# A change to a kernel

A Trainium2 kernel in raw Bass for eight cores. Each change is traced through the code before it is run; then its result is given, and at the end why.

## The reference

~~~python
import numpy as np
import jax
import jax.numpy as jnp
def _softmax(x, axis=-1):
    return jax.nn.softmax(x, axis=axis)
def _gelu(x):
    return jax.nn.gelu(x, approximate=True)
def _silu(x):
    return jax.nn.silu(x)
def _sigmoid(x):
    return jax.nn.sigmoid(x)
def _layernorm(x, axis=-1, eps=1e-5):
    m = jnp.mean(x, axis=axis, keepdims=True)
    v = jnp.var(x, axis=axis, keepdims=True)
    return (x - m) / jnp.sqrt(v + eps)
def _scatter_add(tgt, idx, src, axis=0):
    return tgt.at[idx].add(src)
def _segment_sum(src, seg, n):
    return jax.ops.segment_sum(src, seg, n)
kernel_name = 'mk_seq_preln_d1_jaxref_2048_46e308'
def setup_inputs(seed: int = 0):
    np.random.seed(seed)
    _w = jnp.asarray
    def _L0_attn_setup():
        import jax, jax.numpy as jnp
        import numpy as np
        from jax import lax
        B, N, D = (4, 4096, 2048)
        E = 128
        H = D // E
        CHUNK = 64
        EPS = 1e-06
        def rmsnorm(x, w):
            var = jnp.mean(jnp.square(x), axis=-1, keepdims=True)
            return x * lax.rsqrt(var + EPS) * w
        def chunked_gla(q, v, log_f):
            b, n, h, e = q.shape
            nc = n // CHUNK
            k = 1.0 - jnp.exp(log_f)
            def to_chunks(t):
                return t.reshape(b, nc, CHUNK, h, e).transpose(1, 0, 2, 3, 4)
            qs, ks_, vs, lfs = map(to_chunks, (q, k, v, log_f))
            A = jnp.cumsum(lfs, axis=2)
            mask = jnp.tril(jnp.ones((CHUNK, CHUNK), dtype=bool))
            def step(S, xs):
                qc, kc, vc, Ac = xs
                q_dec = qc * jnp.exp(Ac)
                k_dec = kc * jnp.exp(-Ac)
                scores = jnp.einsum('bthe,bshe->bhts', q_dec, k_dec)
                scores = jnp.where(mask[None, None], scores, 0.0)
                o_intra = jnp.einsum('bhts,bshe->bthe', scores, vc)
                o_inter = jnp.einsum('bthe,bhef->bthf', q_dec, S)
                A_last = Ac[:, -1]
                k_rem = kc * jnp.exp(A_last[:, None] - Ac)
                S_new = jnp.exp(A_last)[..., None] * S + jnp.einsum('bthe,bthf->bhef', k_rem, vc)
                return (S_new, o_intra + o_inter)
            S0 = jnp.zeros((b, h, e, e), dtype=q.dtype)
            _, o = lax.scan(step, S0, (qs, ks_, vs, A))
            return o.transpose(1, 0, 2, 3, 4).reshape(b, n, h, e)
        key = jax.random.key(seed)
        ks = jax.random.split(key, 6)
        std = 0.02
        x = jax.random.normal(ks[0], (B, N, D), dtype=jnp.float32)
        Wq = jax.random.normal(ks[1], (D, D), dtype=jnp.float32) * std
        Wk = jax.random.normal(ks[2], (D, D), dtype=jnp.float32) * std
        Wv = jax.random.normal(ks[3], (D, D), dtype=jnp.float32) * std
        Wo = jax.random.normal(ks[4], (D, D), dtype=jnp.float32) * std
        norm_w = jnp.ones((D,), dtype=jnp.float32)
        return {'x': x, 'Wq': Wq, 'Wk': Wk, 'Wv': Wv, 'Wo': Wo, 'norm_w': norm_w}
    _L0_attn_in = _L0_attn_setup()
    def _L0_ffn_setup():
        import jax, jax.numpy as jnp
        import numpy as np
        B, S, DIM = (2, 2048, 2048)
        INTER = 1024
        E = 8
        K = 2
        N_SHARED = 1
        ROUTE_SCALE = 1.0
        key = jax.random.key(seed)
        ks = jax.random.split(key, 8)
        s_in = 1.0 / np.sqrt(DIM)
        s_hid = 1.0 / np.sqrt(INTER)
        return {'x': jax.random.normal(ks[0], (B, S, DIM), dtype=jnp.float32), 'gate_w': jax.random.normal(ks[1], (E, DIM), dtype=jnp.float32) * s_in, 'w1': jax.random.normal(ks[2], (E, INTER, DIM), dtype=jnp.float32) * s_in, 'w2': jax.random.normal(ks[3], (E, DIM, INTER), dtype=jnp.float32) * s_hid, 'w3': jax.random.normal(ks[4], (E, INTER, DIM), dtype=jnp.float32) * s_in, 'ws1': jax.random.normal(ks[5], (N_SHARED * INTER, DIM), dtype=jnp.float32) * s_in, 'ws2': jax.random.normal(ks[6], (DIM, N_SHARED * INTER), dtype=jnp.float32) * s_hid, 'ws3': jax.random.normal(ks[7], (N_SHARED * INTER, DIM), dtype=jnp.float32) * s_in}
    _L0_ffn_in = _L0_ffn_setup()
    _d = {
        "L0_attn_x": _L0_attn_in["x"],
        "L0_attn_Wq": _L0_attn_in["Wq"],
        "L0_attn_Wk": _L0_attn_in["Wk"],
        "L0_attn_Wv": _L0_attn_in["Wv"],
        "L0_attn_Wo": _L0_attn_in["Wo"],
        "L0_attn_norm_w": _L0_attn_in["norm_w"],
        "L0_ffn_gate_w": _L0_ffn_in["gate_w"],
        "L0_ffn_w1": _L0_ffn_in["w1"],
        "L0_ffn_w2": _L0_ffn_in["w2"],
        "L0_ffn_w3": _L0_ffn_in["w3"],
        "L0_ffn_ws1": _L0_ffn_in["ws1"],
        "L0_ffn_ws2": _L0_ffn_in["ws2"],
        "L0_ffn_ws3": _L0_ffn_in["ws3"],
    }
    _x0 = _d["L0_attn_x"]
    _d["L0_attn_x"] = jax.random.normal(jax.random.fold_in(jax.random.key(seed), 1), (4, 4096, 2048), dtype=_x0.dtype)
    del _x0
    return _d
def reference(L0_attn_x, L0_attn_Wq, L0_attn_Wk, L0_attn_Wv, L0_attn_Wo, L0_attn_norm_w, L0_ffn_gate_w, L0_ffn_w1, L0_ffn_w2, L0_ffn_w3, L0_ffn_ws1, L0_ffn_ws2, L0_ffn_ws3):
    def _L0_attn_ref(x, Wq, Wk, Wv, Wo, norm_w):
        import jax, jax.numpy as jnp
        import numpy as np
        from jax import lax
        B, N, D = (4, 4096, 2048)
        E = 128
        H = D // E
        CHUNK = 64
        EPS = 1e-06
        def rmsnorm(x, w):
            var = jnp.mean(jnp.square(x), axis=-1, keepdims=True)
            return x * lax.rsqrt(var + EPS) * w
        def chunked_gla(q, v, log_f):
            b, n, h, e = q.shape
            nc = n // CHUNK
            k = 1.0 - jnp.exp(log_f)
            def to_chunks(t):
                return t.reshape(b, nc, CHUNK, h, e).transpose(1, 0, 2, 3, 4)
            qs, ks_, vs, lfs = map(to_chunks, (q, k, v, log_f))
            A = jnp.cumsum(lfs, axis=2)
            mask = jnp.tril(jnp.ones((CHUNK, CHUNK), dtype=bool))
            def step(S, xs):
                qc, kc, vc, Ac = xs
                q_dec = qc * jnp.exp(Ac)
                k_dec = kc * jnp.exp(-Ac)
                scores = jnp.einsum('bthe,bshe->bhts', q_dec, k_dec)
                scores = jnp.where(mask[None, None], scores, 0.0)
                o_intra = jnp.einsum('bhts,bshe->bthe', scores, vc)
                o_inter = jnp.einsum('bthe,bhef->bthf', q_dec, S)
                A_last = Ac[:, -1]
                k_rem = kc * jnp.exp(A_last[:, None] - Ac)
                S_new = jnp.exp(A_last)[..., None] * S + jnp.einsum('bthe,bthf->bhef', k_rem, vc)
                return (S_new, o_intra + o_inter)
            S0 = jnp.zeros((b, h, e, e), dtype=q.dtype)
            _, o = lax.scan(step, S0, (qs, ks_, vs, A))
            return o.transpose(1, 0, 2, 3, 4).reshape(b, n, h, e)
        b, n, d = x.shape
        q = jax.nn.silu(x @ Wq.T)
        f = jax.nn.sigmoid(x @ Wk.T)
        log_f = jax.nn.log_sigmoid(f)
        v = x @ Wv.T
        q, v, log_f = (t.reshape(b, n, H, E) for t in (q, v, log_f))
        o = chunked_gla(q, v, log_f)
        o = o.reshape(b, n, d)
        o = rmsnorm(o, norm_w)
        return o @ Wo.T
    def _L0_ffn_ref(x, gate_w, w1, w2, w3, ws1, ws2, ws3):
        import jax, jax.numpy as jnp
        import numpy as np
        B, S, DIM = (2, 2048, 2048)
        INTER = 1024
        E = 8
        K = 2
        N_SHARED = 1
        ROUTE_SCALE = 1.0
        shape = x.shape
        xf = x.reshape(-1, DIM)
        scores = jax.nn.softmax(xf @ gate_w.T, axis=-1)
        weights, idx = jax.lax.top_k(scores, K)
        weights = weights * ROUTE_SCALE
        h = jnp.einsum('td,eid->eti', xf, w1)
        g = jax.nn.silu(h) * jnp.einsum('td,eid->eti', xf, w3)
        eo = jnp.einsum('eti,edi->etd', g, w2)
        comb = jnp.einsum('tke,tk->te', jax.nn.one_hot(idx, E, dtype=xf.dtype), weights)
        y = jnp.einsum('etd,te->td', eo, comb)
        z = jax.nn.silu(xf @ ws1.T) * (xf @ ws3.T) @ ws2.T
        return (y + z).reshape(shape)
    x = L0_attn_x
    x = x + _L0_attn_ref(_layernorm(x, axis=-1), L0_attn_Wq, L0_attn_Wk, L0_attn_Wv, L0_attn_Wo, L0_attn_norm_w)
    x = x + _L0_ffn_ref(_layernorm(x, axis=-1), L0_ffn_gate_w, L0_ffn_w1, L0_ffn_w2, L0_ffn_w3, L0_ffn_ws1, L0_ffn_ws2, L0_ffn_ws3)
    return x
~~~

## The kernel

This version passes the check below. Parts that the changes do not touch are left out, as marked.

~~~python
from collections import deque
import numpy as np
import concourse.bass as bass
import concourse.mybir as mybir
from concourse.bass_utils import run_bass_kernel_spmd
from concourse.alu_op_type import AluOpType as OP
F32 = mybir.dt.float32
BF16 = mybir.dt.bfloat16
I32 = mybir.dt.int32
U32 = mybir.dt.uint32
AF = mybir.ActivationFunctionType
AX = mybir.AxisListType
D = 2048
H = 16
TOK = 2048
PRE = 384
CAP = 640
NX = 8
SLOTS = NX * CAP
EPS_LN = 1e-5
EPS_RMS = 4e-6
FAR = 65536.0
SMALL = 2.0 ** -32
BACK = 2.0 ** 64
SB0 = 16512
BLOCKS = [(8, 8, [(0, 512), (512, 512)])]
BLOCKS += [(e, CAP // 128, [(0, 256), (256, CAP - 256)]) for e in range(NX)]
BLOCKS += [(8, 8, [(0, 512), (512, 512)])]
NB = len(BLOCKS)
# ... lines 30 to 45 stand in the diff
AUSE = [ABUF[:_a].count(ABUF[_a]) for _a in range(24)]
MIXES = ((), (0,), (1, 2), (3,), (4, 5), (6,), (7, 8), (9,))
QH = [(0, 0), (1, 0), (0, 1), (1, 1), (0, 2), (1, 2), (2, 0), (2, 1), (2, 2), (3, 0), (3, 1), (3, 2),
      (4, 0), (4, 1), (0, 3), (4, 2)]
for _h in range(3, H):
    QH += [(1, _h), (2, _h), (3, _h)] + ([(0, _h + 1)] if _h + 1 < H else []) + [(4, _h)]
NG = len(QH)
SLOT = {qh: g for g, qh in enumerate(QH)}
NT = [4 if q else 3 for q, h in QH]
NS = [4 if q in (1, 2, 3) else 3 for q, h in QH]
ON, PH, TC = [], [], []
_at = {}
_on = _tc = 0
for _g, (_q, _h) in enumerate(QH):
    PH.append(_at.get(_h))
    TC.append(_tc)
    _tc += NS[_g]
    _on += 1 if _q else 0
    ON.append(_on)
    _at[_h] = _g
VAT = {0: [(0, 0, 0), (0, 0, 1)], 1: [(0, 1, 0), (0, 1, 1)], 2: [(1, 0, 0), (1, 0, 1)], 3: [(1, 1, 0), (1, 1, 1)],
       5: [(0, 2, 0), (0, 2, 1)], 6: [(1, 2, 0)], 7: [(1, 2, 1)], 8: [(0, 3, 0), (0, 3, 1)],
       9: [(1, 3, 0)], 10: [(1, 3, 1)], 11: [(0, 4, 0), (0, 4, 1)], 12: [(1, 4, 0)], 13: [(1, 4, 1)]}
_rest = [(j, b, a) for j in range(2, 8) for b in range(5) for a in range(2)]
for _g in range(15, NG):
# ... lines 71 to 74 left out
VN = {u: i for i, u in enumerate(VU)}
# ... lines 76 to 96 left out
for _i, _c in enumerate(COPIES):
    COPY_AT[COPY0 + _i * (SLOT[2, 15] - COPY0) // len(COPIES)].append(_c)
# ... lines 99 to 116 left out
class Kernel:
    def __init__(self):
# ... lines 119 to 139 left out
        at = lambda n, s, dt, o: nc.alloc_sbuf_tensor_at(n, s, dt, offset=SB0 + o)
# ... lines 141 to 148 left out
        self.v = [at("v%d" % i, [128, 19, 256], BF16, p) for i, p in enumerate((143360, 161280))]
        self.wv = [at("wv%d" % i, [128, 4096], BF16, p) for i, p in enumerate((153088, 122880))]
# ... lines 151 to 170 left out
        self.iden = at("iden", [128, 128], BF16, o)
# ... lines 172 to 179 left out
        self.G = at("G", [128, 2, 4], F32, o + 3488)
        self.ql = at("ql", [128, 2, 16], F32, o + 5088)
        self.st1 = at("st1", [128, 24], F32, o + 3584)
        self.st2 = at("st2", [128, 24], F32, o + 3712)
        self.mv2 = at("mv2", [128, 4], F32, o + 3808)
        self.lg = at("lg", [128, 8], F32, o + 3872)
        self.mx = at("mx", [128, 8], F32, o + 3904)
        self.ix = at("ix", [128, 8], U32, o + 3936)
        self.ex = at("ex", [128, 8], F32, o + 3968)
        self.rt = at("rt", [128, 16], F32, o + 4000)
        self.m12 = at("m12", [128, 2, 8], F32, o + 4064)
        self.mr = at("mr", [128, 2, 8], F32, o + 4128)
        self.sel = at("sel", [128, 8], BF16, o + 4192)
        self.cnt = at("cnt", [128, 8], F32, o + 4224)
        self.r8 = at("r8", [128, 8], F32, o + 4256)
        self.idx = at("idx", [128, 16, 2], I32, o + 4288)
        self.wts = at("wts", [128, 16, 2], F32, o + 4416)
        self.cov = at("cov", [128, 16, 8], F32, o + 4544)
        self.flag = at("flag", [128, 8], I32, o + 5056)
        self.Gs = at("Gs", [128, 2, 4], F32, o + 5216)
        self.wide = at("wide", [128, 8], I32, o + 5408)
        self.mvp = at("mvp", [128, NX1, 4], F32, o + 5440)
        self.rcol = at("rcol", [128, 32], F32, o + 5248)
        self.g0 = [at("g0_%d" % i, [128, 8, 512], BF16, p) for i, p in enumerate((114688, 122880))]
        self.xg = [at("xg%d" % i, [128, 16, CAP], BF16, 20480 * i) for i in range(2)]
# ... lines 205 to 210 stand in the diff
        gg = [at("gg%d" % i, [128, D], BF16, p)
              for i, p in enumerate((16384, 36864, 57344, 114688, 118784, 61440))]
        self.gg = [gg[0:2], gg[2:4], gg[4:6]]
        self.acc = [self.y1[0], self.y1[1]]
        self.acc += [at("acc%d" % (2 + i), [128, D], F32, p)
                     for i, p in enumerate((172032, 180224, 188416, 196608, 0, 8192, 40960, 49152))]
        ring = [163840, 167936] + [65536 + 4096 * i for i in range(12)] + [135168, 139264, 159744]
        self.wr = [at("wr%d" % i, [128, D], BF16, p) for i, p in enumerate(ring)]
        self.fx = at("fx", [128, 4, D], BF16, 0)
        self.f13 = [at("f13_%d" % i, [128, D], BF16, 16384 + 4096 * i) for i in range(2)]
        self.f2 = [at("f2_%d" % i, [128, D], BF16, 24576 + 4096 * i) for i in range(8)]
        self.fg = at("fg", [128, 8, 512], BF16, 57344)
        self.fs = at("fs", [128, 512], BF16, 65536)
        self.fo = at("fo", [128, D], F32, 66560)
        self.ps = nc.alloc_psum_tensor("ps", [128, 8, 512], F32)
        self.CONSTS = [0.25, -0.5, EPS_LN, EPS_RMS]
        for i, val in enumerate(self.CONSTS):
            nc.const_aps.register(F32, float(val), self.cst[:, i:i + 1])
        sem = nc.alloc_semaphore
        self.d_cst = sem("d_cst")
        self.d_xp = [sem("d_xp%d" % i) for i in range(NSTG)]
        self.d_wk = [sem("d_wk%d" % i) for i in range(3)]
        self.d_wq = [sem("d_wq%d" % i) for i in range(3)]
        self.d_wv = [[sem("d_wv%d_%d" % (i, j)) for j in range(2)] for i in range(2)]
# ... lines 235 to 243 left out
        self.d_eo = [sem("d_eo%d" % i) for i in range(2)]
# ... lines 245 to 247 left out
        self.d_wr = [sem("d_wr%d" % i) for i in range(NRING)]
# ... lines 249 to 301 left out
        self.t_y = sem("t_y")
# ... lines 303 to 307 left out
        self.a_eo = sem("a_eo")
        self.v_eo = sem("v_eo")
        self.v_z = sem("v_z")
        self.v_cmb = sem("v_cmb")
# ... lines 312 to 324 left out
        self.bank = {}
# ... lines 326 to 328 left out
    def halves(self, t, off, step, nt):
        return self.part(t, off, [[65, nt], [step, 2], [1, 64]])
    def groups(self, t, off, nt):
        return self.part(t, off, [[520, 2], [65, nt], [1, 64]])
    def tiles(self, t, nt):
        return self.part(t, 0, [[128, nt], [64, 2], [1, 64]])
    def pbf(self, b):
        return self.ps[:, b, :].bitcast(BF16)
    def take(self, t, key, freed):
        b, cond = self.banks.popleft()
        if cond:
            t.wait_ge(cond[0], cond[1])
        self.banks.append((b, freed))
        self.bank[key] = b
        return b
    def pe_ln(self, t, L):
        q, i = ln_tile(L)
        t.wait_ge(self.v_xn1, L + 1)
        for hf in range(2):
            b = self.take(t, ("ln", L, hf), (self.a_ln, 2 * L + hf + 1))
            for k in range(8):
                ins = t.transpose(self.pbf(b)[:, k * 128:(k + 1) * 128],
                                  self.xp[L % NSTG][:, (8 * hf + k) * 128:(8 * hf + k + 1) * 128],
                                  self.iden[:, :])
# ... lines 353 to 355 left out
    def pe_k(self, t, g):
# ... lines 357 to 360 left out
        b = self.take(t, ("k", g), (self.a_th1, g + 1))
# ... lines 362 to 376 left out
    def pe_v(self, t, u):
# ... lines 378 to 382 left out
        b = self.take(t, ("v", n), (self.a_v, n + 1))
# ... lines 384 to 395 left out
    def pe_wo(self, t, n, dg, f0=0, f1=16):
        if f0 == 0:
            t.wait_ge(self.a_sq, own(SLOT[n // 4 + 1, 15]))
            self.take(t, ("wo", n, dg), (self.v_y1, 4 * n + dg + 1))
        b = self.bank["wo", n, dg]
# ... lines 401 to 409 left out
    def pe_x2(self, t, n, take):
        t.wait_ge(self.v_xn2, n + 1)
        for hf in range(2):
            b = take(t, ("x2", n, hf), (self.a_x2, 2 * n + hf + 1))
            for k in range(8):
                ins = t.transpose(self.pbf(b)[:, k * 128:(k + 1) * 128],
                                  self.xn2[n % 3][:, (8 * hf + k) * 128:(8 * hf + k + 1) * 128],
                                  self.iden[:, :])
            ins.then_inc(self.t_x2, 1)
    def pe_gate(self, t, n, take):
        t.wait_ge(self.a_x2, 2 * n + 2)
        b = take(t, ("gate", n), (self.v_lg, n + 1))
# ... lines 422 to 425 left out
    def pe_rank(self, t, n, take):
        t.wait_ge(self.v_sel, n + 1)
        b = take(t, ("rank", n), (self.v_cnt, n + 1))
# ... lines 429 to 431 left out
    def pe_left(self, t, step, take):
        if step == 1:
            self.pe_gate(t, 14, take)
        elif step == 2:
            self.pe_x2(t, 15, take)
        elif step == 3:
            self.pe_rank(t, 14, take)
            self.pe_gate(t, 15, take)
        elif step == 6:
            self.pe_rank(t, 15, take)
# ... lines 442 to 451 left out
    def pe_kt(self, t, g):
        t.wait_ge(self.v_kd, g + 1)
        b = self.take(t, ("kT", g), (self.a_kT, g + 1))
        for i in range(NS[g]):
            ins = t.transpose(self.pbf(b)[:, i * 128:(i + 1) * 128],
                              self.kd[:, i * 128:(i + 1) * 128], self.iden[:, :])
# ... lines 458 to 489 left out
    def pe_program(self, t):
# ... lines 491 to 542 left out
        for n in range(16):
            for dg in range(4):
# ... lines 545 to 551 left out
                if dg == 0 and n >= 2:
                    self.pe_gate(t, n - 2, self.take)
                if dg == 3 and n >= 2:
                    self.pe_rank(t, n - 2, self.take)
                if dg == 3 and n >= 1:
                    self.pe_x2(t, n - 1, self.take)
# ... lines 558 to 560 left out
        with t.If(r > CAP):
            self.pe_general(t)
    def pe_xg(self, t, e):
        for j in range(5):
            n = 5 * e + j
            t.wait_ge(self.d_xst[j], 16 * (e + 1))
            for hf in range(2):
                b = self.take(t, ("xg", n, hf), (self.v_xg if hf else self.a_xg, n + 1))
                for k in range(8):
                    ins = t.transpose(self.pbf(b)[:, k * 128:(k + 1) * 128],
                                      self.xst[j][:, (8 * hf + k) * 128:(8 * hf + k + 1) * 128],
                                      self.iden[:, :])
            ins.then_inc(self.t_xg, 1)
    def pe_ffn(self, t):
        self.banks.appendleft((7, (self.a_rc, 2)))
        for b in range(NB):
            self.pe_hidden(t, b, BLOCKS[b][2])
            if b == 0:
                t.wait_ge(self.v_flag, 1)
                count = []
                one = t.to_reg(1)
                self.cols = [t.shape_register(e) for e in range(NX)]
                for e in range(NX):
                    width = t.value_load(self.wide[0:1, e:e + 1], min_val=NARROW, max_val=CAP - 256)
                    count.append(width)
                    t.move_shape([self.cols[e]], [[(one, width), (one, one), (one, one), (one, one)]])
            if b < NX:
                self.pe_xg(t, b)
            self.pe_down(t, b)
# ... lines 590 to 599 stand in the diff
            t.wait_ge(self.v_xg, 5 * b)
        for ic in range(8):
            for wh in range(2):
                c = 24 * b + 2 * ic + wh
                t.wait_ge(self.d_wr[c % NRING], 16 * (c // NRING + 1))
                for s, (off, w) in enumerate(splits):
                    n = HN[b, ic, s]
                    if b == 0 and ic == 0 and wh == 0:
                        t.wait_ge(self.a_x2, 8 * (s + 1))
                    if b == NB - 1 and ic == 0 and wh == 0:
                        t.wait_ge(self.d_s3x[s], 64)
                    bk = self.take(t, (wh, b, ic, s), (self.v_g, n) if wh else (self.a_sil, n))
                    if s and 0 < b < NB - 1:
                        self.pe_tail(t, b, c, wh, bk)
                        continue
                    for k in range(16):
                        if b == 0:
                            rhs = self.s0x[s][:, :, k * 128:(k + 1) * 128]
                        elif b < NB - 1:
                            rhs = self.xg[(b - 1) % 2][:, k, off:off + w]
                        else:
                            rhs = self.s3x[s][:, :, k * 128:(k + 1) * 128]
                        ins = t.matmul(self.ps[:, bk, 0:w], self.wr[c % NRING][:, k * 128:(k + 1) * 128], rhs,
                                       start=(k == 0), stop=(k == 15))
                    ins.then_inc(self.t_u3 if wh else self.t_h, 1)
            if b == 0 and ic < 3:
                for step in LATE[ic]:
                    self.pe_left(t, step, self.take)
    def pe_tail(self, t, b, c, wh, bk):
        cols = self.cols[b - 1]
        for k in range(16):
            ins = t.matmul(self.ps[:, bk, 0:CAP - 256].shape_from_register(cols),
                           self.wr[c % NRING][:, k * 128:(k + 1) * 128],
                           self.xg[(b - 1) % 2][:, k, 256:CAP].shape_from_register(cols),
                           start=(k == 0), stop=(k == 15))
        ins.then_inc(self.t_u3 if wh else self.t_h, 1)
    def pe_down(self, t, b):
        nt, splits = BLOCKS[b][1], BLOCKS[b][2]
        t.wait_ge(self.v_g, HN[b, 7, len(splits) - 1])
# ... lines 639 to 645 stand in the diff
        n = YN[b, tt, dg]
# ... lines 647 to 656 stand in the diff
            if 0 < b < NB - 1:
                lhs = self.gb[:, ic, tt * 128:(tt + 1) * 128]
            else:
                lhs = (self.g3 if b else self.g0)[tt // 4][:, ic, (tt % 4) * 128:(tt % 4 + 1) * 128]
# ... lines 661 to 676 stand in the diff
        n = 0
        for e in range(NX):
            for blk in range(4):
                u = 4 * e + blk
                t.wait_ge(self.f_x, 64 * (u + 1))
                for ic in range(8):
                    t.wait_ge(self.f_w13, 32 * (8 * u + ic + 1))
                    if 8 * u + ic:
                        t.wait_ge(self.f_gd, 8 * u + ic)
                    for wh in range(2):
                        for k in range(16):
                            ins = t.matmul(ps[:, wh, :], self.f13[wh][:, k * 128:(k + 1) * 128],
                                           self.fx[:, :, k * 128:(k + 1) * 128],
                                           start=(k == 0), stop=(k == 15))
                    ins.then_inc(self.f_h, 1)
                t.wait_ge(self.f_w2, 128 * (u + 1))
                t.wait_ge(self.f_gd, 8 * (u + 1))
                for tt in range(4):
                    if n:
                        t.wait_ge(self.f_add, n)
                    for dg in range(4):
                        for ic in range(8):
                            ins = t.matmul(ps[:, 4 + dg, :], self.fg[:, ic, tt * 128:(tt + 1) * 128],
                                           self.f2[ic][:, dg * 512:(dg + 1) * 512],
                                           start=(ic == 0), stop=(ic == 7))
                    ins.then_inc(self.f_y, 1)
                    n += 1
    def act_ln(self, a, L):
        q, i = ln_tile(L)
        for hf in range(2):
            a.wait_ge(self.t_ln, 2 * L + hf + 1)
            b = self.bank["ln", L, hf]
            a.copy(self.x_of(q)[:, 8 * hf:8 * hf + 8, i * 128:(i + 1) * 128],
                   self.pbf(b).rearrange("p (k t) -> p k t", t=128)).then_inc(self.a_ln, 1)
# ... lines 711 to 732 left out
    def act_v(self, a, u):
# ... lines 734 to 742 left out
        a.copy(self.v[j % 2][:, r:r + m, :],
               self.ps[:, self.bank["v", n], 0:256 * m].rearrange("p (i e) -> p i e", e=256)
# ... lines 745 to 753 left out
    def act_th1(self, a, g):
# ... lines 755 to 760 left out
        a.activation(self.th[:, 0:w], self.ps[:, self.bank["k", g], 0:w], AF.Tanh,
# ... lines 762 to 779 left out
    def act_x2(self, a, n):
# ... lines 781 to 783 left out
        for hf in range(2):
            a.wait_ge(self.t_x2, 2 * n + hf + 1)
            a.copy(self.x2_of(n)[:, 1024 * hf:1024 * (hf + 1)],
                   self.pbf(self.bank["x2", n, hf])).then_inc(self.a_x2, 1)
# ... lines 788 to 793 left out
    def act_kt(self, a, g):
# ... lines 795 to 798 left out
        a.copy(self.kT[:, 0:w], self.pbf(self.bank["kT", g])[:, 0:w]).then_inc(self.a_kT, 1)
# ... lines 800 to 815 left out
    def act_program(self, a):
# ... lines 817 to 874 left out
        with a.If(r > CAP):
            a.wait_ge(self.f_go, 1)
            for n in range(8 * 4 * NX):
                a.wait_ge(self.f_h, n + 1)
                if n:
                    a.wait_ge(self.f_gd, n)
                a.activation(self.fs[:, :], self.ps[:, 0, :], AF.Silu).then_inc(self.f_sil, 1)
    def act_ffn(self, a):
        for b, (e, nt, splits) in enumerate(BLOCKS):
            for ic in range(8):
                for s, (off, w) in enumerate(splits):
                    n = HN[b, ic, s]
                    a.wait_ge(self.t_h, n)
                    if n > 2:
                        a.wait_ge(self.v_g, n - 2)
                    a.activation(self.sil[n % 2][:, 0:w], self.ps[:, self.bank[0, b, ic, s], 0:w],
                                 AF.Silu).then_inc(self.a_sil, 1)
                if b == 0 and ic == 0:
                    self.act_x2(a, 15)
                if b == 0 and ic < 2:
                    self.act_ex(a, 14 + ic)
            if b < NX:
                for j in range(5):
                    n = 5 * b + j
                    a.wait_ge(self.t_xg, n + 1)
                    a.copy(self.xg[b % 2][:, 0:8, j * 128:(j + 1) * 128],
# ... lines 901 to 914 stand in the diff
            v.wait_ge(self.v_ag1, L)
        for j in range(4):
            ins = v.bn_stats(self.st1[:, 6 * j:6 * j + 6], self.xp[L % NSTG][:, 512 * j:512 * (j + 1)])
        ins.then_inc(self.v_tmp, 1)
        self.nv_tmp += 1
        v.wait_ge(self.v_tmp, self.nv_tmp)
        v.bn_aggr(self.mvp[:, L, 0:2], self.st1[:, :]).then_inc(self.v_ag1, 1)
    def dve_norm(self, v, L):
        v.wait_ge(self.a_rs1, L + 1)
        src = self.xp[L % NSTG]
        v.tensor_scalar(src[:, :], src[:, :], self.mvp[:, L, 0:1], self.mvp[:, L, 3:4],
                        OP.subtract, OP.mult).then_inc(self.v_xn1, 1)
    def dve_gates(self, v, g):
        v.wait_ge(self.a_w, g + 1)
        f = self.groups(self.AB, 1, NT[g])
        w = self.groups(self.AB, 261, NT[g])
        v.tensor_scalar(f, f, 0.5, 0.5, OP.mult, OP.add)
        v.tensor_single_scalar(w, w, 1.0, OP.add).then_inc(self.v_f2, 1)
    def dve_chain(self, v, g):
        nt = NT[g]
        v.wait_ge(self.v_f2, g + 1)
        if g and own(g - 1):
            v.wait_ge(self.v_qt, own(g - 1))
        w = 780 + 65 * nt
# ... lines 939 to 945 left out
        v.tensor_tensor(self.tiles(self.kd, nt), self.halves(self.FW, 0, 781, nt),
                        self.halves(self.FW, 1, 779, nt), OP.subtract).then_inc(self.v_kd, 1)
    def dve_G(self, v, g):
        q, h = QH[g]
        nt = NT[g]
        Gt = self.G[:, g % 2, :]
        first = self.part(self.FW, 64, [[65, nt]])
        end = self.part(self.FW, 520 + 64, [[65, nt]])
# ... lines 954 to 960 left out
        ins = v.scalar_tensor_tensor(Gt[:, 1:nt], end[:, 0:nt - 1], BACK, first[:, 1:nt], OP.mult, OP.mult)
        if q < 4:
            ins = v.tensor_copy(self.ql[:, (q + 1) % 2, h:h + 1], end[:, nt - 1:nt])
        ins.then_inc(self.v_G, 1)
        if q:
            v.wait_ge(self.v_G, g + 1)
            v.tensor_scalar(self.Gs[:, g % 2, 0:nt], Gt[:, 0:nt], BACK, None, OP.mult).then_inc(self.v_Gs, 1)
# ... lines 968 to 1018 left out
    def dve_lg(self, v, n):
# ... lines 1020 to 1022 left out
        v.tensor_copy(self.lg[:, :], self.ps[:, self.bank["gate", n], 0:8]).then_inc(self.v_lg, 1)
# ... lines 1024 to 1044 left out
    def dve_rank(self, v, n):
        b = self.bank["rank", n]
# ... lines 1047 to 1053 left out
    def dve_place(self, v, n):
# ... lines 1055 to 1065 left out
        v.tensor_scalar(rt[:, 6:8], rt[:, 4:6], float(CAP), None, OP.is_ge)
        v.tensor_scalar(rt[:, 10:12], self.ex[:, 0:2], rt[:, 8:9], None, OP.mult)
        v.scalar_tensor_tensor(rt[:, 12:14], rt[:, 2:4], float(CAP), rt[:, 4:6], OP.mult,
# ... lines 1069 to 1080 left out
        ins = v.scalar_tensor_tensor(self.cov[:, n, :], self.m12[:, 1, :], rt[:, 15:16], self.mr[:, 0, :],
                                     OP.mult, OP.add)
        if n == 15:
# ... lines 1084 to 1090 left out
            v.tensor_scalar(self.wide[:, :], self.r8[:, :], float(CAP - 256), None, OP.min)
# ... lines 1092 to 1097 left out
    def dve_wo(self, v):
        v.wait_ge(self.a_rc, 1)
        for n in range(16):
# ... lines 1101 to 1104 left out
            for dg in range(4):
# ... lines 1106 to 1108 left out
                v.scalar_tensor_tensor(y[:, sl], self.ps[:, self.bank["wo", n, dg], :],
# ... lines 1110 to 1126 left out
    def dve_consts(self, v):
        for i, val in enumerate(self.CONSTS):
# ... lines 1129 to 1134 left out
        v.tensor_single_scalar(self.iden[:, :], self.xrow[:, :], 0.0, OP.is_equal)
# ... lines 1136 to 1147 left out
    def dve_program(self, v):
# ... lines 1149 to 1182 left out
        with v.If(r > CAP):
# ... lines 1184 to 1196 left out
    def dve_ffn(self, v):
        for b, (e, nt, splits) in enumerate(BLOCKS):
            for ic in range(8):
                for s, (off, w) in enumerate(splits):
# ... lines 1201 to 1203 left out
                    dst = (self.gb[:, ic, off:off + w] if 0 < b < NB - 1
                           else (self.g3 if b else self.g0)[s][:, ic, :])
                    v.tensor_tensor(dst, self.sil[n % 2][:, 0:w], self.ps[:, self.bank[1, b, ic, s], 0:w],
                                    OP.mult).then_inc(self.v_g, 1)
                if b == 0 and ic < 3:
                    if ic:
                        self.dve_rank(v, 13 + ic)
                    if ic < 2:
                        self.dve_lg(v, 14 + ic)
                    for step in LATE[ic]:
                        self.dve_left(v, step)
                if b == NB - 1:
                    for T in MIXES[ic]:
                        self.dve_mix(v, T)
            if b < NX:
                for j in range(5):
                    n = 5 * b + j
                    v.wait_ge(self.t_xg, n + 1)
                    v.tensor_copy(self.xg[b % 2][:, 8:16, j * 128:(j + 1) * 128],
                                  self.pbf(self.bank["xg", n, 1]).rearrange("p (k t) -> p k t", t=128)
                                  ).then_inc(self.v_xg, 1)
            if b == 0:
                for tt in range(nt):
                    y = self.acc[ABUF[tt]]
                    v.wait_ge(self.d_acc[ABUF[tt]], 16 * (AUSE[tt] + 1))
                    for dg in range(4):
                        sl = slice(dg * 512, (dg + 1) * 512)
                        v.wait_ge(self.t_y, YN[b, tt, dg])
# ... lines 1232 to 1245 stand in the diff
                    y = self.acc[ABUF[T + 8]]
                    if T < 14:
                        self.dve_mix(v, T + 2)
                    v.wait_ge(self.v_mix, T + 1)
                    for dg in range(4):
                        sl = slice(dg * 512, (dg + 1) * 512)
                        v.wait_ge(self.t_y, YN[b, tt, dg])
                        v.tensor_tensor(y[:, sl], self.ps[:, self.bank["y", b, tt, dg], :], y[:, sl],
                                        OP.add).then_inc(self.v_cmb, 1)
    def dve_general(self, v):
        v.wait_ge(self.f_go, 1)
        n = 0
        for e in range(NX):
            for blk in range(4):
                u = 4 * e + blk
                for ic in range(8):
                    v.wait_ge(self.f_sil, 8 * u + ic + 1)
                    if n:
                        v.wait_ge(self.f_y, n)
                    v.tensor_tensor(self.fg[:, ic, :], self.fs[:, :], self.ps[:, 1, :],
                                    OP.mult).then_inc(self.f_gd, 1)
                for tt in range(4):
                    v.wait_ge(self.f_y, n + 1)
                    v.wait_ge(self.f_ld, 16 * (n + 1))
                    for dg in range(4):
                        sl = slice(dg * 512, (dg + 1) * 512)
                        ins = v.scalar_tensor_tensor(self.fo[:, sl], self.ps[:, 4 + dg, :],
                                                     self.cov[:, 4 * blk + tt, e:e + 1], self.fo[:, sl],
# ... lines 1274 to 1284 left out
    def pool_wv(self, p, j):
# ... lines 1286 to 1289 left out
        for hf in range(2):
            p.dma_start(self.wv[w][:, 2048 * hf:2048 * (hf + 1)],
                        self.wv_t[j, :, 2048 * hf:2048 * (hf + 1)]).then_inc(self.d_wv[w][hf], 16)
# ... lines 1293 to 1314 left out
    def pool_gather(self, p, T):
        if T < 3:
            for i in range(2):
                p.wait_ge(self.d_eo[i], 16 * 20)
            p.wait_ge(self.d_x2, 16 * 16)
            p.wait_ge(self.t_gate, 16)
        else:
            p.wait_ge(self.v_mix, T - 2)
        for c in range(2):
            p.indirect_dma_start(self.gg[T % 3][c][:, :], None, self.eo[:, :],
                                 bass.IndirectOffsetOnAxis(self.idx[:, T, c:c + 1].bitcast(U32), 0),
                                 bounds_check=self.limit, oob_is_err=False).then_inc(self.d_gg[T % 3], 16)
    def pool_chunk(self, p, c):
        b, j = c // 24, c % 24
        e = BLOCKS[b][0]
        if c == 0:
            p.wait_ge(self.t_o, 64)
            p.wait_ge(self.d_cp, 16 * len(COPIES))
        elif c == 2:
            p.wait_ge(self.t_wo, 64)
        elif c == 14:
            for i in range(3):
                p.wait_ge(self.d_sc[i], 32 * len(range(i, 16, 3)))
            p.wait_ge(self.t_x2, 32)
        elif c == 16:
            p.wait_ge(self.d_x2, 16 * 16)
            p.wait_ge(self.t_gate, 16)
        elif c >= NRING:
            o, i = (c - NRING) // 24, (c - NRING) % 24
# ... lines 1344 to 1350 stand in the diff
        self.limit = p.to_reg(SLOTS - 1)
        p.iota(self.xrow[:, :], [[-1, 128]], channel_multiplier=1,
               allow_small_or_imprecise_dtypes=True).then_inc(self.p_iota, 1)
        p.iota(self.iota8[:, :], [[1, 8]], channel_multiplier=0,
               allow_small_or_imprecise_dtypes=True).then_inc(self.p_iota, 1)
        for L in range(7):
            self.pool_x(p, L)
        self.pool_wk(p, 0)
        self.pool_wq(p, 0)
        self.pool_wv(p, 0)
        self.pool_x(p, 7)
        self.pool_wk(p, 1)
        self.pool_x(p, 8)
        self.pool_wv(p, 1)
        self.pool_wq(p, 1)
        p.dma_start(self.nw[:, :], self.nw_t[:, :]).then_inc(self.d_cst, 16)
        p.dma_start(self.gw[:, :], self.gw_t[:, :]).then_inc(self.d_cst, 16)
        self.pool_x(p, 9)
        self.pool_x(p, 10)
        self.pool_wk(p, 2)
        self.pool_x(p, 11)
        self.pool_wq(p, 2)
        for L in range(12, NX1):
            self.pool_x(p, L)
        for g, (q, h) in enumerate(QH):
# ... lines 1376 to 1394 left out
        for c in range(14, 24 * NB):
            if c == 24 * NB - 6:
                for T in range(3):
                    self.pool_gather(p, T)
            if c == 24 * NB - 2:
# ... lines 1400 to 1405 left out
        with p.If(r > CAP):
# ... lines 1407 to 1443 left out
    def sp_acc(self, s, a):
# ... lines 1445 to 1454 left out
        else:
            s.wait_ge(self.t_u3, HN[NB - 1, 7, 1])
# ... lines 1457 to 1459 left out
    def sp_out(self, s, a):
# ... lines 1461 to 1465 left out
        else:
            if T < 8:
                s.wait_ge(self.v_mix, T + 1)
            else:
                s.wait_ge(self.v_cmb, 4 * (T - 7))
            dst = self.out
        s.dma_start(dst[T * 128:(T + 1) * 128, :], self.acc[b][:, :]).then_inc(self.d_out[b], 16)
    def sp_last(self, s):
        for dg in range(4):
            sl = slice(dg * 512, (dg + 1) * 512)
            s.wait_ge(self.v_cmb, 29 + dg)
            s.dma_start(self.out[15 * 128:16 * 128, sl], self.acc[ABUF[23]][:, sl]).then_inc(
                self.d_out[ABUF[23]], 16)
    def sp_xst(self, s, e, j):
# ... lines 1480 to 1485 left out
        r = e * CAP + j * 128
        s.dma_start(self.xst[j][:, :], self.xs[r:r + 128, :]).then_inc(self.d_xst[j], 16)
    def sp_program(self, s):
# ... lines 1489 to 1497 left out
        self.sp_wo(s, 2)
        self.sp_wo(s, 3)
        for n in range(16):
            self.sp_y1(s, n)
            if n + 2 < 16:
                self.sp_x(s, n + 2)
            if n:
                self.sp_x2(s, n - 1)
        self.sp_x2(s, 15)
        self.sp_acc(s, 0)
        self.sp_acc(s, 1)
        for j in range(5):
            self.sp_xst(s, 0, j)
        for a in range(2, 5):
            self.sp_acc(s, a)
        for a in range(8):
            self.sp_out(s, a)
            if a + 5 < 8:
                self.sp_acc(s, a + 5)
            if a < 5:
                self.sp_xst(s, 1, a)
        for e in range(NX):
            if 1 <= e < NX - 1:
                for j in range(5):
# ... lines 1522 to 1529 stand in the diff
                    s.wait_ge(self.t_u3, HN[7, 7, 1])
                    s.wait_ge(self.d_x2, 16 * 16)
                    s.dma_start(self.s3x[0][:, tt, :], self.x2d[8 + tt, :, :]).then_inc(self.d_s3x[0], 16)
                if e == 2:
                    self.sp_acc(s, 8 + tt)
            if e == 6:
                s.wait_ge(self.t_xg, 40)
                for tt in range(4):
                    s.dma_start(self.s3x[1][:, tt, :], self.x2d[12 + tt, :, :]).then_inc(self.d_s3x[1], 16)
        self.sp_acc(s, 13)
        for a in range(8, 23):
            self.sp_out(s, a)
            if a < 14:
                self.sp_acc(s, a + 6)
            if a == 15:
                for i in range(20, 24):
                    self.sp_acc(s, i)
        self.sp_last(s)
        for i in range(9):
            s.wait_ge(self.d_out[i], 16 * ABUF.count(i))
        s.wait_ge(self.d_out[9], 64)
        s.wait_ge(self.v_flag, 1)
        r = s.value_load(self.flag[0:1, 0:1])
        with s.If(r > CAP):
            s.wait_ge(self.t_y, YN[NB - 1, 7, 3])
            s.nop().then_inc(self.f_go, 1)
            n = 0
            for e in range(NX):
                for blk in range(4):
# ... lines 1559 to 1563 left out
                    for tt in range(4):
                        T = 4 * blk + tt
# ... lines 1566 to 1630 left out
~~~

## The check

Each version is built for the chip and then run in the instruction-level simulator with its race detector on. The run must end, and the outputs must be finite and agree with the reference within bounds. A version can fail by a data race, a semaphore race, a deadlock, NaN or inf, wrong values, a read of memory that it has not written, or a refusal by the build. The simulator fills memory that was never written with NaN and refuses most reads of bytes that still belong to an earlier tile.

## Change 1, to the kernel above

~~~diff
--- before.py
+++ after.py
@@ -30,16 +30,25 @@
 NARROW = 128
 HN = {}
 YN = {}
+EN = {}
 _h = _y = 0
 for _b, (_e, _nt, _sp) in enumerate(BLOCKS):
     for _ic in range(8):
         for _s in range(len(_sp)):
             _h += 1
             HN[_b, _ic, _s] = _h
-    for _t in range(_nt):
+    for _t in ((0, 1, 2, 4, 3) if _nt == 5 else range(_nt)):
         for _d in range(4):
             _y += 1
             YN[_b, _t, _d] = _y
+    if _nt == 5:
+        for _d in range(2):
+            _y += 1
+            YN[_b, 5, _d] = _y
+        for _i, _t in enumerate((0, 1, 2, 4, 3, 5)):
+            for _d in range(2 if _t < 5 else 1):
+                EN[_b, _t, _d] = 11 * (_b - 1) + 2 * _i + _d + 1
+    YN[_b] = YN[_b, 3 if _nt == 5 else _nt - 1, 3]
 NRING = 17
 NACC = 10
 ABUF = [0, 1, 2, 3, 4, 0, 1, 2] + [3, 4, 0, 1, 2, 5] + [3, 4, 0, 1, 2, 5] + [6, 7, 8, 9]
@@ -205,6 +214,7 @@
         self.xst = [at("xst%d" % i, [128, D], BF16, 40960 + 4096 * i) for i in range(5)]
         self.gb = at("gb", [128, 8, CAP], BF16, 114688)
         self.eos = [at("eos%d" % i, [128, D], BF16, p) for i, p in enumerate((124928, 131072))]
+        self.yT = at("yT", [128, D], BF16, 61440)
         self.sil = [at("sil%d" % i, [128, 512], BF16, o + 1024 + 1024 * i) for i in range(2)]
         self.s3x = [at("s3x%d" % i, [128, 4, D], BF16, p) for i, p in enumerate((0, 40960))]
         self.g3 = [at("g3_%d" % i, [128, 8, 512], BF16, p) for i, p in enumerate((20480, 28672))]
@@ -590,10 +600,18 @@
             if 0 < b < NB - 1:
                 banks = deque(self.banks)
                 with t.If(count[b - 1] > 256):
-                    self.pe_fifth(t, b, True)
+                    t.move_shape([self.cols[b - 1]],
+                                 [[(one, count[b - 1] - 256), (one, one), (one, one), (one, one)]])
+                    self.pe_yt(t, b, True)
+                    for dg in range(4):
+                        self.pe_y(t, b, 3, dg)
+                    self.pe_back(t, b, True)
                 self.banks = banks
                 with t.Else():
-                    self.pe_fifth(t, b, False)
+                    self.pe_yt(t, b, False)
+                    for dg in range(4):
+                        self.pe_y(t, b, 3, dg)
+                    self.pe_back(t, b, False)
     def pe_hidden(self, t, b, splits):
         if 0 < b < NB - 1:
             t.wait_ge(self.a_xg, 5 * b)
@@ -639,7 +657,7 @@
         for ic in range(8):
             c = 24 * b + 16 + ic
             t.wait_ge(self.d_wr[c % NRING], 16 * (c // NRING + 1))
-        for tt in range(4 if nt == 5 else nt):
+        for tt in range(3 if nt == 5 else nt):
             for dg in range(4):
                 self.pe_y(t, b, tt, dg)
     def pe_y(self, t, b, tt, dg):
@@ -647,10 +665,10 @@
         if b == 0:
             freed = (self.v_z, n)
         elif b < NB - 1:
-            m = (b - 1) * 10 + tt * 2 + dg // 2 + 1
+            m = EN[b, tt, dg // 2]
             freed = (self.v_eo, m) if dg % 2 else (self.a_eo, m)
         else:
-            freed = (self.v_cmb, n - YN[NB - 2, CAP // 128 - 1, 3])
+            freed = (self.v_cmb, n - YN[NB - 2, 5, 1])
         bk = self.take(t, ("y", b, tt, dg), freed)
         for ic in range(8):
             c = 24 * b + 16 + ic
@@ -661,16 +679,38 @@
             ins = t.matmul(self.ps[:, bk, :], lhs, self.wr[c % NRING][:, dg * 512:(dg + 1) * 512],
                            start=(ic == 0), stop=(ic == 7))
         ins.then_inc(self.t_y, 1)
-    def pe_fifth(self, t, b, some):
+    def pe_yt(self, t, b, some):
+        cols = self.cols[b - 1]
         for dg in range(4):
-            if some:
-                self.pe_y(t, b, 4, dg)
+            m = EN[b, 4, dg // 2]
+            bk = self.take(t, ("y", b, 4, dg), (self.v_eo, m) if dg % 2 else (self.a_eo, m))
+            if not some:
+                t.matmul(self.ps[:, bk, 0:8], self.gb[:, 0, 0:128], self.wr[(24 * b + 16) % NRING][:, 0:8],
+                         start=True, stop=True).then_inc(self.t_y, 1)
                 continue
-            m = (b - 1) * 10 + 8 + dg // 2 + 1
-            bk = self.take(t, ("y", b, 4, dg), (self.v_eo, m) if dg % 2 else (self.a_eo, m))
-            c = 24 * b + 16
-            t.matmul(self.ps[:, bk, 0:8], self.gb[:, 0, 0:128], self.wr[c % NRING][:, 0:8],
-                     start=True, stop=True).then_inc(self.t_y, 1)
+            for f in range(4 * dg, 4 * dg + 4):
+                for ic in range(8):
+                    c = 24 * b + 16 + ic
+                    ins = t.matmul(self.ps[:, bk, f % 4 * 128:(f % 4 + 1) * 128].shape_from_register(cols),
+                                   self.wr[c % NRING][:, f * 128:(f + 1) * 128],
+                                   self.gb[:, ic, 512:CAP].shape_from_register(cols),
+                                   start=(ic == 0), stop=(ic == 7))
+            ins.then_inc(self.t_y, 1)
+    def pe_back(self, t, b, some):
+        t.wait_ge(self.a_eo, EN[b, 4, 1])
+        t.wait_ge(self.v_eo, EN[b, 4, 1])
+        for hf in range(2):
+            m = EN[b, 5, 0]
+            bk = self.take(t, ("y", b, 5, hf), (self.v_eo, m) if hf else (self.a_eo, m))
+            if not some:
+                t.matmul(self.ps[:, bk, :], self.iden[:, :], self.gb[:, 0, 0:512],
+                         start=True, stop=True).then_inc(self.t_y, 1)
+                continue
+            for k in range(8):
+                f = 8 * hf + k
+                ins = t.transpose(self.pbf(bk)[:, k * 128:(k + 1) * 128], self.yT[:, f * 128:(f + 1) * 128],
+                                  self.iden[:, :])
+            ins.then_inc(self.t_y, 1)
     def pe_general(self, t):
         ps = self.ps
         t.wait_ge(self.f_go, 1)
@@ -901,14 +941,18 @@
                            self.pbf(self.bank["xg", n, 0]).rearrange("p (k t) -> p k t", t=128)
                            ).then_inc(self.a_xg, 1)
             if 0 < b < NB - 1:
-                for tt in range(nt):
+                for tt in (0, 1, 2, 4, 3):
                     m = (b - 1) * 5 + tt
-                    if m >= 2:
+                    if m >= 2 and tt < 4:
                         a.wait_ge(self.d_eo[m % 2], 16 * (m // 2))
                     for dg in (0, 2):
                         a.wait_ge(self.t_y, YN[b, tt, dg])
-                        a.copy(self.eos[m % 2][:, dg * 512:(dg + 1) * 512],
+                        a.copy((self.eos[m % 2] if tt < 4 else self.yT)[:, dg * 512:(dg + 1) * 512],
                                self.ps[:, self.bank["y", b, tt, dg], :]).then_inc(self.a_eo, 1)
+                m = (b - 1) * 5 + 4
+                a.wait_ge(self.d_eo[m % 2], 16 * (m // 2))
+                a.wait_ge(self.t_y, YN[b, 5, 0])
+                a.copy(self.eos[m % 2][:, 0:1024], self.pbf(self.bank["y", b, 5, 0])).then_inc(self.a_eo, 1)
     def dve_stats(self, v, L):
         v.wait_ge(self.d_xp[L % NSTG], 16 * (L // NSTG + 1))
         if L:
@@ -1232,14 +1276,19 @@
                         v.tensor_tensor(y[:, sl], self.ps[:, self.bank["y", b, tt, dg], :], y[:, sl],
                                         OP.add).then_inc(self.v_z, 1)
             elif b < NB - 1:
-                for tt in range(nt):
+                for tt in (0, 1, 2, 4, 3):
                     m = (b - 1) * 5 + tt
-                    if m >= 2:
+                    if m >= 2 and tt < 4:
                         v.wait_ge(self.d_eo[m % 2], 16 * (m // 2))
                     for dg in (1, 3):
                         v.wait_ge(self.t_y, YN[b, tt, dg])
-                        v.tensor_copy(self.eos[m % 2][:, dg * 512:(dg + 1) * 512],
+                        v.tensor_copy((self.eos[m % 2] if tt < 4 else self.yT)[:, dg * 512:(dg + 1) * 512],
                                       self.ps[:, self.bank["y", b, tt, dg], :]).then_inc(self.v_eo, 1)
+                m = (b - 1) * 5 + 4
+                v.wait_ge(self.d_eo[m % 2], 16 * (m // 2))
+                v.wait_ge(self.t_y, YN[b, 5, 1])
+                v.tensor_copy(self.eos[m % 2][:, 1024:D],
+                              self.pbf(self.bank["y", b, 5, 1])).then_inc(self.v_eo, 1)
             else:
                 for tt in range(nt):
                     T = 8 + tt
@@ -1344,7 +1393,7 @@
             if i < 16:
                 p.wait_ge(self.t_u3, HN[o, i // 2, len(BLOCKS[o][2]) - 1])
             else:
-                p.wait_ge(self.t_y, YN[o, BLOCKS[o][1] - 1, 3])
+                p.wait_ge(self.t_y, YN[o])
         src = self.wcb[CPY[e, j], :, :] if (e, j) in CPY else self.w_block(e, j)
         p.dma_start(self.wr[c % NRING][:, :], src).then_inc(self.d_wr[c % NRING], 16)
     def pool_program(self, p):
@@ -1522,8 +1571,9 @@
                     self.sp_xst(s, e + 1, j)
             for tt in range(5):
                 m = 5 * e + tt
-                s.wait_ge(self.a_eo, 2 * (m + 1))
-                s.wait_ge(self.v_eo, 2 * (m + 1))
+                done = EN[e + 1, tt, 1] if tt < 4 else EN[e + 1, 5, 0]
+                s.wait_ge(self.a_eo, done)
+                s.wait_ge(self.v_eo, done)
                 r = e * CAP + tt * 128
                 s.dma_start(self.eo[r:r + 128, :], self.eos[m % 2][:, :]).then_inc(self.d_eo[m % 2], 16)
                 if e == 6 and tt < 4:
~~~

### Trace

**Step 1. Inventory.**
- Constants: new `EN`; `YN` order for five-tile blocks becomes 0,1,2,4,3, then two entries for tile 5; `YN[_b]` is the last w2 read.
- `__init__`: `yT`, 4096 bytes at 61440.
- `pe_ffn`: in `If`, a `move_shape`, then `pe_yt`, tile 3, `pe_back`; `Else` mirrors them.
- `pe_down`: tiles 0 to 2 only.
- `pe_y`: freeing values come from `EN`; the last block subtracts `YN[NB - 2, 5, 1]`.
- `pe_yt`, `pe_back`: transposed fifth tile, then PE transposes back.
- `act_ffn`, `dve_ffn`: order 0,1,2,4,3; tile 4 goes to `yT`; one extra copy into `eos`.
- `pool_chunk`: w2 release waits `YN[o]`.
- `sp_program`: store waits use `EN`.

**Step 2. Do the counts of t_y agree?** Block 0 ends at 32. In block 1, tiles 0,1,2 give 33..44, tile 4 gives 45..48, tile 3 gives 49..52, tile 5 gives 53,54. PE issues 12 in `pe_down`, then 4, 4 and 2 in either branch. Block 5 starts after 32+4*22=120, and block 8 ends at 208. The last block frees with `n - 208`, so its first is `v_cmb` 1 and its last 32, which fits `29 + dg` in `sp_last`. Both branches increment ten times, so the count does not depend on the token count.

**Step 3. a_eo and v_eo.** In block 1 tiles 0,1,2,4,3 take 1-2, 3-4, 5-6, 7-8, 9-10, and tile 5 takes 11. ACT copies dg 0 and 2 of each in that order, then hf 0: eleven. DVE copies dg 1 and 3, then hf 1: eleven. Block 8 ends at 88. SP waits 2, 4, 6, 10, 11 for tiles 0..4, each at or after both copies of that tile. The counts hold.

**Step 4. Are the eos buffers reused safely?** `m` for block 1 is 0..4. Tile 4 no longer waits when it goes to `yT`. Its final copy waits `d_eo[m % 2], 16 * (m // 2)`: m=4 needs two stores on `d_eo[0]`, m=0 and m=2. Tile 3 (m=3) needs one on `d_eo[1]`, m=1. Block 2 tile 0 (m=5) needs two on `d_eo[1]`, m=1 and m=3. At m=39 it is 19 stores. SP stores in m order, so each parity count names exactly the earlier stores, and a wait never meets a partial later increment because a later store of the same parity needs this copy first.

**Step 5. Banks.** Eight banks rotate. The ten takes after tile 2 are yt 0..3, tile 3 0..3, back 0..1. yt 0 reuses the bank of tile 1 dg 0 (`a_eo` 3). Tile 3 dg 0 reuses tile 2 dg 0. back 0 reuses yt 0, freed by `a_eo` 7; back 1 reuses yt 1, freed by `v_eo` 7. `pe_back` already waits both for 8. The next block's first takes reuse yt 2 and yt 3, freed at 8. `self.banks = banks` restores the snapshot, and both branches append identical conditions. No PE write meets a reader in one bank.

**Step 6. Can this wait in a circle?** `pe_back` needs ACT and DVE to reach 8. Those need tile 2's copy, which waits the store of m-2, which needs tile 0's copies. Nothing before 8 needs tile 3 or tile 5. ACT's tile 3 needs the store of tile 1 only. SP at e=6 waits `HN[7, 7, 1]`, already passed by PE before block 7's outputs. `pool_chunk` needs the 20th t_y of the block, given before `pe_back`, and `pe_back` needs no chunk. There is no cycle.

**Step 7. Arithmetic of the fifth tile.** Stationary `wr[...][:, f * 128:(f + 1) * 128]` is [128 inter, 128 features]; moving is `gb[:, ic, 512:CAP]`, tokens. The output is feature by token at bank columns `f % 4 * 128`. dg 0 holds f=0..3, dg 3 holds 12..15. Copied to `yT[:, dg * 512...]`, f lands at f*128. The transpose gives token by feature at k*128; hf 0 fills `eos[:, 0:1024]`, hf 1 the rest. Correct.

Four groups share one bank, each with `start`. The Trainium skill's PSUM page says `first_mm` clears bits of the whole bank but not data. Each group ends before the next starts, so no partial sum is lost. Widths: `count > 256` leaves 1..128 columns, tokens 512 and up, all filled by `pe_tail`. The shape register is last used by this block's hidden phase, so rewriting it harms nobody. Whether the builder objects to the range of `count[b - 1] - 256` is not shown; inside the `If` it is positive.

**Step 8. Do unwritten PSUM columns bring NaN?** The copy reads all 512 columns, of which up to 127 per group are stale. Banks were filled earlier, by block 0's 512-wide outputs. A stale bf16 pair read as fp32 takes its exponent from a finite bf16. A stale token column stays in its own token's row after the transpose, and rows beyond the expert's count are not gathered.

The opposite view is riskier: fp32 words read as bf16 may decode to NaN in their low halves. In the `Else` branch `pe_back` writes all 512 columns with `self.iden[:, :]` times `gb[:, 0, 0:512]`; bf16 values carried exactly in fp32 have zero low halves, so `pbf` reads finite values. In the `If` branch eight transposes fill all 1024 slots in even runs. Closed by full coverage in both.

**Step 9. Who else owns 61440..65536?** `xst[4]` ends at 61440 and the ring begins at 65536. `s3x[1]` ends at 57344. `gg[5]` is the same range, gathered for T=2 first; `pool_gather` waits `16 * 20` on both `d_eo`, hence `v_eo` 88, hence the last transpose of `yT`. `fg` belongs to the general path, after the output. Earlier-phase tenants stand partly in omitted lines; but chunks 0, 14 and 16 wait for `d_cp`, `d_sc` and `d_x2`, and PE needs those chunks in block 0, before the first `yT` write.

**Step 10. yT between engines.** PE waits `a_eo` and `v_eo` for `EN[b, 4, 1]`, so all four column quarters are written. Rewrite in block b+1 follows a wait on `YN[b + 1, 4, dg]`, later than the transposes; the Trainium skill states that MATMULs complete in program order. Both directions are ordered.

**Step 11. Ring and gb.** The last read of a w2 chunk is tile 3 dg 3, which is `YN[o]`. `pe_back` in `Else` reads `gb`; the next writer of `gb` multiplies a PSUM result of block b+1's hidden phase, issued later on PE. The exact waits are in omitted lines 1201 to 1203, but the wait on PE that this data dependence needs also covers the earlier read. The gather over `gb` bytes is behind `d_eo` as well.

**Step 12. Weighing.** No fault was found in counts, banks, layout or lifetimes. The riskiest new access is the bf16 reading of the bank after `pe_back` when the fifth tile is empty, closed by the identity matmul over all 512 columns; next is `yT` under the gathers, closed by the `d_eo` waits. What remains is the builder's treatment of the subtracted register value and unseen users of the old numbering. The forecast is a pass.

Verdict before the run: it passes the check (chance of passing: 87 in 100).

### Result

The version passed the check. It also gave the right result on a Trainium2 chip.

## Why change 1 passed

A near version produced NaN or inf:

~~~text
NonfiniteError: ps has 205 nan elements, 0.156402587890625%
~~~

From that version to this one:

~~~diff
--- before.py
+++ after.py
@@ -606,5 +606,5 @@
                     for dg in range(4):
                         self.pe_y(t, b, 3, dg)
-                    self.pe_back(t, b, 8)
+                    self.pe_back(t, b, True)
                 self.banks = banks
                 with t.Else():
@@ -612,5 +612,5 @@
                     for dg in range(4):
                         self.pe_y(t, b, 3, dg)
-                    self.pe_back(t, b, 1)
+                    self.pe_back(t, b, False)
     def pe_hidden(self, t, b, splits):
         if 0 < b < NB - 1:
@@ -697,5 +697,5 @@
                                    start=(ic == 0), stop=(ic == 7))
             ins.then_inc(self.t_y, 1)
-    def pe_back(self, t, b, n):
+    def pe_back(self, t, b, some):
         t.wait_ge(self.a_eo, EN[b, 4, 1])
         t.wait_ge(self.v_eo, EN[b, 4, 1])
@@ -703,5 +703,9 @@
             m = EN[b, 5, 0]
             bk = self.take(t, ("y", b, 5, hf), (self.v_eo, m) if hf else (self.a_eo, m))
-            for k in range(n):
+            if not some:
+                t.matmul(self.ps[:, bk, :], self.iden[:, :], self.gb[:, 0, 0:512],
+                         start=True, stop=True).then_inc(self.t_y, 1)
+                continue
+            for k in range(8):
                 f = 8 * hf + k
                 ins = t.transpose(self.pbf(bk)[:, k * 128:(k + 1) * 128], self.yT[:, f * 128:(f + 1) * 128],
~~~

The easiest place to break is the fifth tile's return trip when `count[b - 1] > 256` is false. ACT and DVE still copy `self.pbf(...)`, all 1024 bf16 values of a bank. `back` 0 and 1 take the banks of `pe_yt` dg 0 and 1. The `Else` arm wrote only columns `0:8` there, so tile 1's fp32 outputs mostly remain. The low half of an fp32 word is arbitrary bits and can decode as a bf16 NaN.

`t.matmul(self.ps[:, bk, :], self.iden[:, :], self.gb[:, 0, 0:512], ...)` prevents that. It overwrites all 512 words with exact bf16 values, so each low half is zero and each high half finite.

The near version called `self.pe_back(t, b, 1)`: one transpose, 128 bf16 slots, leaving 896 slots of old fp32 words. The message fits: 205 elements at 0.1564 % gives 131072 = 128 × 1024, one bank read as bf16. About 57344 leftover low halves at 1 in 256 gives roughly 224. The message names `ps`, not the copy, but only `pe_back` differs between the two versions, so the read is of a bank it fills; whether ACT's or DVE's copy was refused is not shown. The deciding rule comes from the code's bitcast and the message: the simulator refuses an ACT or DVE copy that reads nonfinite bf16 values.

The trace in hindsight. The forecast was right. Step 8 decided it: it asked what fp32 leftovers look like through `pbf` and closed that with the full-width matmul.

Step 8 also says "up to 127 per group are stale". That holds in the `If` arm only; in `Else` the dg banks keep 504 of 512 columns. They are read as fp32, so its finiteness argument still applies.

Step 6 says "Nothing before 8 needs tile 3 or tile 5". That holds within one block; block 2's tile 0 (m=5) waits for the store of m=3, and its tile 1 (m=6) for the store of m=4. Both come earlier, so no cycle forms.

Steps 9 and 11 lean partly on left-out lines. The result settles the subtracted register value and, on the paths that ran, any unseen users of the old numbering.

To carry over. When a PSUM bank that held fp32 results is read back through a bf16 bitcast, check that every arm, including the one with no work, overwrites every word the copy reads with values whose halves both decode as finite.
